# Start-up of the scan stretch: order of the GPSIMD constant set-up, the first two batches' norms and turns, and TensorE filler matmuls

A Trainium2 kernel in Tile, reviewed for correctness before it was run.

## The reference

~~~python
import numpy as np
import jax
import jax.numpy as jnp
def _softmax(x, axis=-1):
    return jax.nn.softmax(x, axis=axis)
def _gelu(x):
    return jax.nn.gelu(x, approximate=True)
def _silu(x):
    return jax.nn.silu(x)
def _sigmoid(x):
    return jax.nn.sigmoid(x)
def _layernorm(x, axis=-1, eps=1e-05):
    m = jnp.mean(x, axis=axis, keepdims=True)
    v = jnp.var(x, axis=axis, keepdims=True)
    return (x - m) / jnp.sqrt(v + eps)
def _scatter_add(tgt, idx, src, axis=0):
    return tgt.at[idx].add(src)
def _segment_sum(src, seg, n):
    return jax.ops.segment_sum(src, seg, n)
kernel_name = 'mk_hybrid_d1_jaxref_r4_c0610b'
def setup_inputs(seed: int=0):
    np.random.seed(seed)
    _w = jnp.asarray
    def _L0_attn_a_setup():
        import jax, jax.numpy as jnp
        import numpy as np
        DECAY = 0.9
        key = jax.random.key(seed)
        ks = jax.random.split(key, 8)
        B, L, d_model = (4, 512, 256)
        d_state = 16
        d_inner = 2 * d_model
        x = jax.random.normal(ks[0], (B, L, d_model), dtype=jnp.float32)
        Win = jax.random.normal(ks[1], (d_model, d_inner), dtype=jnp.float32) / np.sqrt(d_model)
        bin_ = jnp.zeros((d_inner,), dtype=jnp.float32)
        Bp = jax.random.normal(ks[2], (d_inner, d_state), dtype=jnp.float32) * 0.01
        Cp = jax.random.normal(ks[3], (d_state, d_inner), dtype=jnp.float32) * 0.01
        Dp = jnp.ones((d_inner,), dtype=jnp.float32)
        Wout = jax.random.normal(ks[4], (d_inner, d_model), dtype=jnp.float32) / np.sqrt(d_inner)
        bout = jnp.zeros((d_model,), dtype=jnp.float32)
        return {'x': x, 'Win': Win, 'bin_': bin_, 'Bp': Bp, 'Cp': Cp, 'Dp': Dp, 'Wout': Wout, 'bout': bout}
    _L0_attn_a_in = _L0_attn_a_setup()
    def _L0_attn_b_setup():
        import jax, jax.numpy as jnp
        import numpy as np
        B, T, D, H = (1, 1024, 256, 16)
        DK = D // H
        SCALE = 1.0 / float(np.sqrt(DK))
        NEG = -1000000000.0
        key = jax.random.key(seed)
        k1, k2, k3 = jax.random.split(key, 3)
        x = jax.random.normal(k1, (B, T, D), dtype=jnp.float32)
        Wqkv = jax.random.normal(k2, (3 * D, D), dtype=jnp.float32) * 0.02
        Wout = jax.random.normal(k3, (D, D), dtype=jnp.float32) * 0.02
        return {'x': x, 'Wqkv': Wqkv, 'Wout': Wout}
    _L0_attn_b_in = _L0_attn_b_setup()
    def _L0_ffn_setup():
        import jax, jax.numpy as jnp
        import numpy as np
        B, S, D = (1, 512, 256)
        E, F = (16, 256)
        NG, TKG, K = (4, 2, 4)
        NSH = 2
        SCALE = 2.5
        STD = 0.02
        EPG = E // NG
        def _route(x_flat, router_w, bias):
            logits = x_flat.astype(jnp.float32) @ router_w.T
            scores = jax.nn.sigmoid(logits)
            s = scores + bias[None, :]
            sg = s.reshape(-1, NG, EPG)
            group_score = jax.lax.top_k(sg, 2)[0].sum(-1)
            gidx = jax.lax.top_k(group_score, TKG)[1]
            gmask = jnp.sum(jax.nn.one_hot(gidx, NG, dtype=jnp.float32), axis=1) > 0
            emask = jnp.repeat(gmask, EPG, axis=1)
            masked = jnp.where(emask, s, -1.0)
            topk_idx = jax.lax.top_k(masked, K)[1]
            tw = jnp.take_along_axis(scores, topk_idx, axis=1)
            tw = tw / (tw.sum(-1, keepdims=True) + 1e-20)
            tw = tw * SCALE
            return (topk_idx, tw)
        key = jax.random.key(seed)
        ks = jax.random.split(key, 8)
        return {'hidden_states': jax.random.normal(ks[0], (B, S, D), jnp.float32), 'router_w': jax.random.normal(ks[1], (E, D), jnp.float32) * STD, 'bias': jnp.zeros((E,), jnp.float32), 'gate_w': jax.random.normal(ks[2], (E, D, F), jnp.float32) * STD, 'up_w': jax.random.normal(ks[3], (E, D, F), jnp.float32) * STD, 'down_w': jax.random.normal(ks[4], (E, F, D), jnp.float32) * STD, 'sh_gate_w': jax.random.normal(ks[5], (D, NSH * F), jnp.float32) * STD, 'sh_up_w': jax.random.normal(ks[6], (D, NSH * F), jnp.float32) * STD, 'sh_down_w': jax.random.normal(ks[7], (NSH * F, D), jnp.float32) * STD}
    _L0_ffn_in = _L0_ffn_setup()
    _d = {'L0_attn_a_x': _L0_attn_a_in['x'], 'L0_attn_a_Win': _L0_attn_a_in['Win'], 'L0_attn_a_bin_': _L0_attn_a_in['bin_'], 'L0_attn_a_Bp': _L0_attn_a_in['Bp'], 'L0_attn_a_Cp': _L0_attn_a_in['Cp'], 'L0_attn_a_Dp': _L0_attn_a_in['Dp'], 'L0_attn_a_Wout': _L0_attn_a_in['Wout'], 'L0_attn_a_bout': _L0_attn_a_in['bout'], 'L0_attn_b_Wqkv': _L0_attn_b_in['Wqkv'], 'L0_attn_b_Wout': _L0_attn_b_in['Wout'], 'L0_ffn_router_w': _L0_ffn_in['router_w'], 'L0_ffn_bias': _L0_ffn_in['bias'], 'L0_ffn_gate_w': _L0_ffn_in['gate_w'], 'L0_ffn_up_w': _L0_ffn_in['up_w'], 'L0_ffn_down_w': _L0_ffn_in['down_w'], 'L0_ffn_sh_gate_w': _L0_ffn_in['sh_gate_w'], 'L0_ffn_sh_up_w': _L0_ffn_in['sh_up_w'], 'L0_ffn_sh_down_w': _L0_ffn_in['sh_down_w']}
    _x0 = _d['L0_attn_a_x']
    _d['L0_attn_a_x'] = jax.random.normal(jax.random.fold_in(jax.random.key(seed), 1), (8, 512, 256), dtype=_x0.dtype)
    del _x0
    return _d
def reference(L0_attn_a_x, L0_attn_a_Win, L0_attn_a_bin_, L0_attn_a_Bp, L0_attn_a_Cp, L0_attn_a_Dp, L0_attn_a_Wout, L0_attn_a_bout, L0_attn_b_Wqkv, L0_attn_b_Wout, L0_ffn_router_w, L0_ffn_bias, L0_ffn_gate_w, L0_ffn_up_w, L0_ffn_down_w, L0_ffn_sh_gate_w, L0_ffn_sh_up_w, L0_ffn_sh_down_w):
    def _L0_attn_a_ref(x, Win, bin_, Bp, Cp, Dp, Wout, bout):
        import jax, jax.numpy as jnp
        import numpy as np
        DECAY = 0.9
        B, L, _ = x.shape
        d_inner, d_state = Bp.shape
        xi = jax.nn.silu(x @ Win + bin_)
        xt_seq = jnp.swapaxes(xi, 0, 1)
        def step(h, xt):
            h = h * DECAY + xt[:, :, None] * Bp[None, :, :]
            y = jnp.einsum('bij,ji->bi', h, Cp) + Dp * xt
            return (h, y)
        h0 = jnp.zeros((B, d_inner, d_state), dtype=x.dtype)
        _, ys = jax.lax.scan(step, h0, xt_seq)
        y = jnp.swapaxes(ys, 0, 1)
        return y @ Wout + bout
    def _L0_attn_b_ref(x, Wqkv, Wout):
        import jax, jax.numpy as jnp
        import numpy as np
        B, T, D, H = (1, 1024, 256, 16)
        DK = D // H
        SCALE = 1.0 / float(np.sqrt(DK))
        NEG = -1000000000.0
        b, t, d = x.shape
        qkv = jnp.einsum('btd,ed->bte', x, Wqkv)
        qkv = qkv.reshape(b, t, 3, H, DK).transpose(2, 0, 3, 1, 4)
        q, k, v = (qkv[0], qkv[1], qkv[2])
        scores = jnp.einsum('bhtd,bhsd->bhts', q, k) * SCALE
        scores = jnp.clip(scores, -10.0, 10.0)
        mask = jnp.triu(jnp.full((t, t), NEG, dtype=scores.dtype), k=1)
        scores = scores + mask[None, None, :, :]
        attn = jax.nn.softmax(scores, axis=-1)
        out = jnp.einsum('bhts,bhsd->bhtd', attn, v)
        out = out.transpose(0, 2, 1, 3).reshape(b, t, d)
        return jnp.einsum('btd,ed->bte', out, Wout)
    def _L0_ffn_ref(hidden_states, router_w, bias, gate_w, up_w, down_w, sh_gate_w, sh_up_w, sh_down_w):
        import jax, jax.numpy as jnp
        import numpy as np
        B, S, D = (1, 512, 256)
        E, F = (16, 256)
        NG, TKG, K = (4, 2, 4)
        NSH = 2
        SCALE = 2.5
        STD = 0.02
        EPG = E // NG
        def _route(x_flat, router_w, bias):
            logits = x_flat.astype(jnp.float32) @ router_w.T
            scores = jax.nn.sigmoid(logits)
            s = scores + bias[None, :]
            sg = s.reshape(-1, NG, EPG)
            group_score = jax.lax.top_k(sg, 2)[0].sum(-1)
            gidx = jax.lax.top_k(group_score, TKG)[1]
            gmask = jnp.sum(jax.nn.one_hot(gidx, NG, dtype=jnp.float32), axis=1) > 0
            emask = jnp.repeat(gmask, EPG, axis=1)
            masked = jnp.where(emask, s, -1.0)
            topk_idx = jax.lax.top_k(masked, K)[1]
            tw = jnp.take_along_axis(scores, topk_idx, axis=1)
            tw = tw / (tw.sum(-1, keepdims=True) + 1e-20)
            tw = tw * SCALE
            return (topk_idx, tw)
        x = hidden_states.reshape(-1, D)
        topk_idx, tw = _route(x, router_w, bias)
        combine = (jax.nn.one_hot(topk_idx, E, dtype=tw.dtype) * tw[..., None]).sum(1)
        h = jnp.einsum('td,edf->etf', x, gate_w)
        u = jnp.einsum('td,edf->etf', x, up_w)
        y = jnp.einsum('etf,efd->etd', jax.nn.silu(h) * u, down_w)
        routed = jnp.einsum('etd,te->td', y, combine)
        sh = jax.nn.silu(x @ sh_gate_w) * (x @ sh_up_w) @ sh_down_w
        return (routed + sh).reshape(hidden_states.shape)
    x = L0_attn_a_x
    x = x + _L0_attn_a_ref(_layernorm(x, axis=-1), L0_attn_a_Win, L0_attn_a_bin_, L0_attn_a_Bp, L0_attn_a_Cp, L0_attn_a_Dp, L0_attn_a_Wout, L0_attn_a_bout)
    x = x + _L0_ffn_ref(_layernorm(x, axis=-1), L0_ffn_router_w, L0_ffn_bias, L0_ffn_gate_w, L0_ffn_up_w, L0_ffn_down_w, L0_ffn_sh_gate_w, L0_ffn_sh_up_w, L0_ffn_sh_down_w)
    x = x + _L0_attn_b_ref(_layernorm(x, axis=-1), L0_attn_b_Wqkv, L0_attn_b_Wout)
    x = x + _L0_ffn_ref(_layernorm(x, axis=-1), L0_ffn_router_w, L0_ffn_bias, L0_ffn_gate_w, L0_ffn_up_w, L0_ffn_down_w, L0_ffn_sh_gate_w, L0_ffn_sh_up_w, L0_ffn_sh_down_w)
    return x
~~~

## The kernel before

This version passed the check below.

Parts that the change does not touch are left out, as marked.

~~~python
from contextlib import ExitStack, nullcontext
import numpy as np
import concourse.bass as bass
import concourse.tile as tile
from concourse import mybir
from concourse.masks import make_identity
from concourse._compat import with_exitstack
FP = mybir.dt.float32
AF = mybir.ActivationFunctionType
ALU = mybir.AluOpType
AX = mybir.AxisListType
P = 128
SQ = 32
QUAD = P // SQ
B, T, D = 8, 512, 256
NT = T // P
KD = D // P
DI, DS = 512, 16
NI = DI // P
DECAY = 0.9
H, DK = 16, 16
HG = 4
NO = H * DK // P
VC = DK + 1
E, F = 16, 256
NSH = 2
KF = F // P
EG, TKG, TK = 4, 2, 4
EPG = E // EG
ROUTE_SCALE = 2.5
NTOK = B * T
BLK = P
NBLK = (TK * NTOK - E) // BLK + E
REG = NTOK + BLK
LIKELY = TK * NTOK // BLK + E // 2
NROW = E * REG + BLK
SAME = 4
ROW = D + 2 * TK + SAME
HALF = ROW + D
NJ = NTOK // BLK
KEYS = [*((b + 1) * T for b in range(B - 1)), NTOK - T // 2, NTOK]
DONE = [TK * rows // BLK + E - 1 for rows in KEYS]
CAND = NJ * E // P
WEXP = 2 * KD * F + KF * D
I32 = mybir.dt.int32
U32 = mybir.dt.uint32
EPS = 1e-5
CLIP = 10.0
KB, COLS = 9, 6
HALVED = 1597463007.0
PACE = 2
SENT = 4
HELD = 6
AHEAD = 6
BY_PE = 3
IDLE, FIRST = 14, 2
PICKS = 5
ES, QK = 6, 6
ATT_SCALE = 0.25
TOP, LOW = float(np.exp(CLIP)), float(np.exp(-CLIP))
BANKS = [((0,), 4 * P), ((3, 1), 4 * P), ((2,), 2 * P)]
# ... lines 62 to 84 left out
):
    nc = tc.nc
    const = ctx.enter_context(tc.tile_pool(name="const", bufs=1))
    xpool = ctx.enter_context(tc.tile_pool(name="xpool", bufs=3))
    work = ctx.enter_context(tc.tile_pool(name="work", bufs=2))
    small = ctx.enter_context(tc.tile_pool(name="small", bufs=2))
    stage, instead = {}, {}
    def bank(shape, name: str, kind: str = "one"):
        kind = instead.get(kind, kind)
        return stage[kind].tile(shape, FP, tag=kind, name=name)
    def banks_of(**many):
        pools = ExitStack()
        for kind, bufs in many.items():
            stage[kind] = pools.enter_context(
                tc.tile_pool(name=f"ps_{kind}", bufs=bufs, space=bass.MemoryType.PSUM)
            )
        return pools
    dram = ctx.enter_context(tc.tile_pool(name="dram", bufs=1, space=bass.MemoryType.DRAM))
    xg = [dram.tile([NROW, ROW], FP, name=f"xg_{i}") for i in range(2)]
    parts = [[dram.tile([NTOK + BLK, D], FP, name=f"part_{i}_{j}") for j in range(2)] for i in range(2)]
    x_tiles = {}
    def values(name: str):
        return work.tile([P, NT * (H * VC + 32 - VC)], FP, tag="v", name=name)
    def load_x(b: int):
        x_sb = xpool.tile([P, NT, D], FP, tag="x", name=f"x_{b}")
# ... lines 110 to 118 left out
    def load_sum(i: int, b: int, more, known=lambda load: None):
        x_sb = xpool.tile([P, NT, D], FP, tag="x", name=f"x{i}_{b}")
# ... lines 121 to 127 left out
                yield
        return added()
    load_x(0)
    ones = const.tile([P, P], FP, name="ones")
    nc.vector.memset(ones, 1.0)
    neg_half = const.tile([P, NT], FP, name="neg_half")
    nc.vector.memset(neg_half, -0.5)
    ident = const.tile([P, P], FP, name="ident")
    make_identity(nc, ident)
    late = []
    w_scan = const.tile([P, 2 * KD * DI], FP, tag="w_sa", name="w_scan")
    w_in_sb = w_scan[:, 0 : KD * DI].rearrange("p (k i) -> p k i", k=KD)
    nc.scalar.dma_start(out=w_in_sb, in_=w_in.rearrange("(p k) i -> p k i", p=P))
    b_in_sb = const.tile([P, NI], FP, name="b_in_sb")
    nc.gpsimd.dma_start(out=b_in_sb, in_=b_in.rearrange("(c p) -> p c", p=P))
    d_sb = const.tile([P, NI], FP, name="d_sb")
    nc.gpsimd.dma_start(out=d_sb, in_=d_skip.rearrange("(c p) -> p c", p=P))
    bc_parts = work.tile([P, 3, NI, DS], FP, tag="col", name="bc_parts", bufs=COLS)
    bp_sb, cp_sb, bc_all = (bc_parts[:, n] for n in range(3))
    nc.gpsimd.dma_start(out=bp_sb, in_=b_proj.rearrange("(c p) j -> p c j", p=P))
    nc.gpsimd.dma_start(out=cp_sb, in_=c_proj_t.rearrange("(c p) j -> p c j", p=P))
    w_out_sb = w_scan[:, KD * DI :].rearrange("p (c d) -> p c d", c=NI)
    b_out_sb = const.tile([P, D], FP, name="b_out_sb")
    nc.gpsimd.dma_start(out=b_out_sb, in_=b_out.partition_broadcast(P))
    load_x(1)
    nc.sync.dma_start(out=w_out_sb, in_=w_out.rearrange("(c p) d -> p c d", p=P))
    rw_sb = const.tile([P, KD, SQ], FP, name="rw_sb")
    rb_sb = const.tile([P, E], FP, name="rb_sb")
    def load_router():
        nc.gpsimd.memset(rw_sb, 0.0)
        nc.gpsimd.dma_start(out=rw_sb[:, :, 0:E], in_=router_t.rearrange("(p k) e -> p k e", p=P))
        nc.gpsimd.dma_start(out=rb_sb, in_=route_bias.partition_broadcast(P))
    late.append(load_router)
    pending = []
    def by_vector(op, *args):
        pending.append(lambda: tc.keep_in_program_order(op(*args)))
    sg_sb = const.tile([P, KD, NSH * F], FP, name="sg_sb")
    su_sb = const.tile([P, KD, NSH * F], FP, name="su_sb")
    sd_sb = const.tile([P, NSH * KF, D], FP, name="sd_sb")
# ... lines 167 to 174 left out
    w_all = const.tile([P, E * WEXP], FP, name="w_all")
# ... lines 176 to 184 left out
    before = const.tile([P, EG, EG], FP, name="before")
    def make_before():
        nc.gpsimd.memset(before, 1.0)
        nc.gpsimd.affine_select(
            out=before,
            in_=before,
            compare_op=ALU.is_gt,
            fill=0.0,
            base=0,
            pattern=[[1, EG], [-1, EG]],
            channel_multiplier=0,
        )
    late.append(make_before)
    decay = const.tile([P, 1], FP, name="decay")
    nc.vector.memset(decay, DECAY)
    begun = const.tile([P, 1], FP, name="begun")
    nc.scalar.activation(begun, decay, AF.Sigmoid)
    by_vector(nc.vector.tensor_mul, bc_all, bp_sb, cp_sb)
    bc_sb = const.tile([P, NI], FP, name="bc_sb")
    by_vector(nc.vector.tensor_reduce, bc_sb, bc_all, AX.X, ALU.add)
    def load_attention_weights():
        w_att = const.tile([P, KD * 4 * D], FP, tag="w_sa", name="w_att")
# ... lines 207 to 211 left out
    parity = const.tile([P, 2], FP, name="parity")
# ... lines 213 to 215 left out
    causal = const.tile([P, 2, P], FP, name="causal")
    def make_causal():
        nc.gpsimd.memset(causal, TOP)
        nc.gpsimd.affine_select(
            out=causal, in_=causal, compare_op=ALU.is_ge, fill=0.0, base=0, pattern=[[0, 2], [1, P]], channel_multiplier=-1
        )
    late.append(make_causal)
    tri = const.tile([P, P], FP, name="tri")
    def make_tri():
        nc.gpsimd.memset(tri, 1.0)
        nc.gpsimd.affine_select(
            out=tri, in_=tri, compare_op=ALU.is_gt, fill=0.0, base=0, pattern=[[1, P]], channel_multiplier=-1
        )
    late.append(make_tri)
    numbers = const.tile([P, E], FP, name="numbers")
    region = const.tile([P, E], FP, name="region")
    number = const.tile([P, NBLK], FP, name="number")
    def count_up():
        nc.gpsimd.iota(numbers, [[1, E]], base=0, channel_multiplier=0, allow_small_or_imprecise_dtypes=True)
        for e in range(E):
            nc.gpsimd.memset(region[:, e : e + 1], float(e * REG))
        nc.gpsimd.iota(number, [[1, NBLK]], base=1, channel_multiplier=0, allow_small_or_imprecise_dtypes=True)
    late.append(count_up)
    mine = const.tile([P, E], FP, name="mine")
    by_vector(nc.vector.tensor_reduce, mine, ident.rearrange("p (g e) -> p e g", e=E), AX.X, ALU.add)
    groups = const.tile([P, P // E], FP, name="groups")
    by_vector(nc.vector.tensor_reduce, groups, ident.rearrange("p (g e) -> p g e", e=E), AX.X, ALU.add)
    cand_e = const.tile([P, 1], FP, name="cand_e")
    spelled = const.tile([P, E], FP, name="spelled")
    by_vector(nc.vector.tensor_mul, spelled, mine, numbers)
    by_vector(nc.vector.tensor_reduce, cand_e, spelled, AX.X, ALU.add)
    cand_j = const.tile([P, CAND], FP, name="cand_j")
    by_vector(nc.vector.tensor_mul, spelled[:, 0 : P // E], groups, numbers[:, 0 : P // E])
    by_vector(nc.vector.tensor_reduce, cand_j[:, 0:1], spelled[:, 0 : P // E], AX.X, ALU.add)
    for c in range(1, CAND):
        by_vector(nc.vector.tensor_scalar, cand_j[:, c : c + 1], cand_j[:, 0:1], float(c * (P // E)), None, ALU.add)
    below = const.tile([P, E], FP, name="below")
    by_vector(nc.vector.tensor_scalar, below, numbers, cand_e, None, ALU.is_lt)
    cand_at = const.tile([P, 2, CAND], FP, name="cand_at")
    by_vector(nc.vector.tensor_scalar, cand_at[:, 1, :], cand_j, float(BLK), None, ALU.mult)
    for c in range(CAND):
        by_vector(nc.vector.tensor_scalar, cand_at[:, 0, c : c + 1], cand_e, float(WEXP), None, ALU.mult)
        by_vector(
            nc.vector.scalar_tensor_tensor, cand_at[:, 1, c : c + 1], cand_e, float(REG), cand_at[:, 1, c : c + 1], ALU.mult, ALU.add
        )
    zeros = const.tile([P, ROW], FP, name="zeros")
    def make_zeros():
        nc.gpsimd.memset(zeros, 0.0)
        nc.gpsimd.iota(zeros[:, D + 2 * TK :].bitcast(I32), [[0, SAME]], base=NTOK, channel_multiplier=1)
    late.insert(0, make_zeros)
    later = [lambda e=e: load_expert(e) for e in range(E)]
    for i in range(2):
        later.append(
            lambda i=i: free(f"xg{i}", nc.sync.dma_start(out=xg[i][E * REG :, :], in_=zeros))
        )
        for j in range(2):
            later.append(lambda i=i, j=j: nc.sync.dma_start(out=parts[i][j][NTOK:, :], in_=zeros[:, 0:D]))
    shares = B - 2
    class Piece:
        def __init__(self, columns: int, steps):
            self.columns, self.steps = columns, steps
    def behind(*pieces):
        def steps():
            for piece in pieces:
                yield from piece.steps
        return Piece(sum(piece.columns for piece in pieces), steps())
    def beside(*pieces):
        def steps():
            done = dict.fromkeys(range(len(pieces)), 0)
            while done:
# ... lines 286 to 289 left out
                else:
                    done[k] += step
                    yield step
        return Piece(sum(piece.columns for piece in pieces), steps())
    def timed(steps, *places):
        def scaled():
# ... lines 296 to 300 left out
            for _ in steps:
                pass
        return Piece(1, scaled())
    def spread(first: float, last: float, many: int):
        return [first + (last - first) * k / many for k in range(many)]
    def some(steps, many: int):
        for _ in range(many):
            yield next(steps)
    def issue(piece):
        for _ in piece.steps:
            pass
    wide = []
    def turned(src, tag: str, into, copies, home=None, past=None):
        rows = src()
        if home is None:
            dst = work.tile([P, KD, T], FP, tag="kb4", name=f"xT_{tag}", bufs=KB)
        else:
            dst = home(f"xT_{tag}")
        into(dst)
        for k in range(KD):
            pt = bank([P, NT, P], f"pt_{tag}_{k}")
            for t in range(NT):
                with tc.issue_after(past[-1].ins) if past else nullcontext():
                    nc.tensor.transpose(pt[:, t, :], rows[:, t, :].rearrange("p (q k) -> p k q", k=KD)[:, k], ident)
            flat = pt.rearrange("p t q -> p (t q)")
            copies[k](dst[:, k, :], flat)
            yield T // 2
    def by_shares(src, tag: str, into, into_rows: bool):
        rows = src()
        through = dram.tile([T, D], FP, name=f"through_{tag}")
# ... lines 331 to 338 left out
        dst = work.tile([P, KD, T], FP, tag="kb4", name=f"xT_{tag}", bufs=KB)
# ... lines 340 to 346 left out
        yield 0
    by_both = (nc.scalar.copy, nc.vector.tensor_copy)
    by_scalar = (nc.scalar.copy, nc.scalar.copy)
    def normed(b: int, tag: str, place, by_vector: bool = False, pinned: bool = False, past=lambda: None):
        keep = tc.keep_in_program_order if pinned else lambda made: made
        x_sb = x_tiles[b]
        stats = small.tile([P, NT, 6], FP, tag="stats", name=f"stats_{tag}")
        mv = small.tile([P, NT, 2], FP, tag="mv", name=f"mv_{tag}")
        for t in range(NT):
            keep(nc.vector.bn_stats(stats[:, t, :], x_sb[:, t, :]))
            keep(nc.vector.bn_aggr(mv[:, t, :], stats[:, t, :]))
            yield
        rstd = small.tile([P, NT], FP, tag="rstd", name=f"rstd_{tag}")
        if by_vector:
            var = small.tile([P, NT], FP, tag="var", name=f"var_{tag}", bufs=1)
            keep(nc.vector.tensor_scalar(var, mv[:, :, 1], EPS, None, ALU.add))
            bits = small.tile([P, NT], I32, tag="bits", name=f"bits_{tag}", bufs=1)
            keep(nc.vector.tensor_scalar(bits, var.bitcast(I32), 1, None, ALU.logical_shift_right))
            keep(nc.vector.tensor_scalar(rstd.bitcast(I32), bits, -1.0, HALVED, ALU.mult, ALU.add))
            off = small.tile([P, NT], FP, tag="off", name=f"off_{tag}", bufs=1)
            for _ in range(3):
                keep(nc.vector.tensor_mul(off, rstd, rstd))
                keep(nc.vector.scalar_tensor_tensor(off, off, -0.5, var, ALU.mult, ALU.mult))
                keep(nc.vector.scalar_tensor_tensor(rstd, off, 1.5, rstd, ALU.add, ALU.mult))
            yield
        else:
            nc.vector.tensor_scalar(rstd, mv[:, :, 1], EPS, None, ALU.add)
            nc.gpsimd.tensor_tensor(rstd, rstd, neg_half, ALU.pow)
        xn = place()
        for t in range(NT):
            with tc.issue_after(past().ins) if past() is not None else nullcontext():
                keep(
                    nc.vector.tensor_scalar(
                        xn[:, t, :], x_sb[:, t, :], mv[:, t, 0:1], rstd[:, t : t + 1], ALU.subtract, ALU.mult
                    )
                )
            yield
    def kb4(name: str):
        return work.tile([P, NT, D], FP, tag="kb4", name=name, bufs=KB)
    def add_projection(b: int, lhs_of, w_sb, n: int, tag: str):
        x_sb = x_tiles[b]
        for half in range(2):
            py = bank([P, 2, D], f"py_{tag}_{half}")
            for j in range(2):
                t = 2 * half + j
                for c in range(n):
                    nc.tensor.matmul(
                        py[:, j, :],
                        lhsT=lhs_of(c)[:, t * P : (t + 1) * P],
# ... lines 396 to 402 left out
    class Scan:
        mixture, ahead, copies, turns = 0, 1, by_scalar, (0.75, 0.79)
        early = 0
        norms, scores, choose = (0.08, 0.2, 0.32, 0.4), (0.53, 0.57, 0.65, 0.69), (0.71, 0.97)
        last_rows, last_scores = (0.26, 0.33), (0.43, 0.46)
        def load(self, b: int):
            if b + 1 < B and b > 0:
                with tc.issue_after(load_x(b + 1).ins):
                    for load in later[b - 1 :: shares]:
                        load()
        def end(self):
            pass
        def project(self, b: int, xnT):
            def steps():
                x_sb = x_tiles[b]
                for t in range(NT):
                    nc.gpsimd.tensor_add(x_sb[:, t, :], x_sb[:, t, :], b_out_sb)
                    yield 1
            return xnT, Piece(NT, steps())
        def main(self, b: int, xnT):
            tag = f"s{b}"
            def steps():
                y_sb = []
                for c in range(NI):
                    pz = bank([P, T], f"pz_{tag}_{c}")
                    for k in range(KD):
                        nc.tensor.matmul(
                            pz,
                            lhsT=w_in_sb[:, k, c * P : (c + 1) * P],
# ... lines 432 to 436 left out
                    xi = work.tile([P, T], FP, tag="col", name=f"xi_{tag}_{c}", bufs=COLS)
                    nc.scalar.activation(xi, pz, AF.Sigmoid, bias=bias)
                    nc.vector.scalar_tensor_tensor(xi, pz, bias, xi, ALU.add, ALU.mult)
                    state = work.tile([P, T], FP, tag="col", name=f"state_{tag}_{c}", bufs=COLS)
                    nc.vector.tensor_tensor_scan(state, decay.to_broadcast([P, T]), xi, 0.0, ALU.mult, ALU.add)
                    nc.scalar.mul(xi, xi, d_sb[:, c : c + 1])
                    if c % 2 == 0:
                        y_sb.append(work.tile([P, 2, T], FP, tag="kb4", name=f"y_{tag}_{c}", bufs=KB))
# ... lines 445 to 449 left out
                yield from add_projection(b, lambda c: y_sb[c // 2][:, c % 2, :], w_out_sb, NI, tag)
            return Piece((KD + 1) * NI * T + NT * NI * D, steps())
    def kept(values, rows: int, n: int, most: int, tag: str):
        sel = small.tile([P, rows, n], FP, tag=f"sel{n}", name=f"sel_{tag}")
        step = min(rows, T // (n * n))
        for r in range(0, rows, step):
# ... lines 456 to 459 left out
            gt = work.tile([P, step, n, n], FP, tag="col", name=f"gt_{tag}_{r}", bufs=COLS)
            eq = work.tile([P, step, n, n], FP, tag="col", name=f"eq_{tag}_{r}", bufs=COLS)
# ... lines 462 to 465 left out
            nc.vector.tensor_reduce(sel[:, r : r + step, :], gt, AX.X, ALU.add)
        nc.vector.tensor_scalar(sel, sel, float(most), None, ALU.is_lt)
        return sel
    counts = [region, region]
    gained = {}
    every = [small.tile([P, len(KEYS), E], FP, tag="every", name=f"every_{i}", bufs=1) for i in range(2)]
    class Route:
        def __init__(self, i: int, b: int, copies):
            self.i, self.b, self.tag, self.copies = i, b, f"m{i}_{b}", copies
            self.held = {}
            self.rest = choices(i, b, self.tag, self.held, b < B - 1)
        def place(self):
            rows = work.tile([P, NT, ROW], FP, tag="rows", name=f"sorted_{self.tag}")
            tc.keep_in_program_order(
                nc.gpsimd.iota(
                    rows[:, :, D + 2 * TK :].bitcast(I32), [[P, NT], [0, SAME]], base=self.b * T, channel_multiplier=1
                )
# ... lines 483 to 503 left out
    def logits(i: int, b: int, tag: str, held):
# ... lines 505 to 518 left out
        turned_pl = work.tile([P, NT, SQ], FP, tag="col", name=f"logit_{tag}", bufs=COLS)
        nc.vector.transpose(turned_pl, pl)
        pl = turned_pl[:, :, 0:E]
        score = small.tile([P, NT, E], FP, tag="score", name=f"score_{tag}")
# ... lines 523 to 529 left out
    def choices(i: int, b: int, tag: str, held, paced: bool):
        rows, score = held["rows"], held["score"]
        s = small.tile([P, NT, E], FP, tag="s", name=f"s_{tag}")
        nc.vector.tensor_add(s, score, rb_sb.unsqueeze(1).to_broadcast([P, NT, E]))
        s4 = s.rearrange("p t (g i) -> p (t g) i", i=EPG)
        hi = small.tile([P, NT * EG, 2], FP, tag="hi", name=f"hi_{tag}")
        lo = small.tile([P, NT * EG, 2], FP, tag="lo", name=f"lo_{tag}")
        nc.vector.tensor_tensor(hi, s4[:, :, 0:2], s4[:, :, 2:4], ALU.max)
        nc.vector.tensor_tensor(lo, s4[:, :, 0:2], s4[:, :, 2:4], ALU.min)
        top = small.tile([P, NT * EG, 3], FP, tag="top", name=f"top_{tag}")
# ... lines 540 to 543 left out
        group = small.tile([P, NT, EG], FP, tag="group", name=f"group_{tag}")
# ... lines 545 to 551 left out
        best = small.tile([P, NT, 8], FP, tag="best", name=f"best_{tag}")
        which = small.tile([P, NT, 8], U32, tag="which", name=f"which_{tag}")
# ... lines 554 to 561 left out
        pick = work.tile(shape, FP, tag="col", name=f"pick_{tag}", bufs=COLS)
# ... lines 563 to 569 left out
        sel = small.tile([P, NT, E], FP, tag="sel", name=f"sel_{tag}")
# ... lines 571 to 577 left out
        row = small.tile([P, NT + 1, E], FP, tag="row", name=f"row_{tag}", bufs=3)
# ... lines 579 to 582 left out
        where = small.tile([P, NT, E], FP, tag="where", name=f"where_{tag}", bufs=1)
# ... lines 584 to 589 left out
        def of_choices(values, tag: str):
            found = work.tile(shape, FP, tag="col", name=f"found_{tag}", bufs=COLS)
# ... lines 592 to 596 left out
            got = small.tile([P, NT, TK], FP, tag="choices", name=f"choices_{tag}")
            nc.vector.tensor_reduce(got, found, AX.X, ALU.add)
            return got
        slots = small.tile([P, NT * TK], U32, tag="slots", name=f"slots_{tag}")
# ... lines 601 to 605 left out
        den = small.tile([P, NT], FP, tag="den", name=f"den_{tag}")
# ... lines 607 to 637 left out
    def behind_of(made, other):
        tc.add_manual_dep(
# ... lines 640 to 643 left out
        )
    def free(group: str, made):
        tc.declare_no_dep(made.ins, group=group, reason="rows of their own")
        tc.add_to_no_dep_group(group, made.ins)
    def blocks(i: int, table):
        tag = f"b{i}"
        ends = small.tile([1, E], I32, tag="ends", name=f"ends_{tag}", bufs=1)
# ... lines 651 to 662 left out
        def wide_tile(name: str, rows: int, of=FP):
            flat = work.tile([P, T], of, tag="col", name=f"{name}_{tag}", bufs=COLS)
# ... lines 665 to 674 left out
        ends = small.tile([P, 3, keys + 1], FP, tag="block_ends", name=f"block_ends_{tag}", bufs=1)
# ... lines 676 to 678 left out
        many = small.tile([1, 1], I32, tag="many", name=f"many_{tag}", bufs=1)
# ... lines 680 to 693 left out
        among, here = (
            work.tile(shape, FP, tag="col", name=f"{name}_{tag}", bufs=COLS) for name in ("among", "here")
# ... lines 696 to 703 left out
        at = small.tile([P, CAND], FP, tag="at", name=f"at_{tag}", bufs=1)
# ... lines 705 to 707 left out
        chosen = work.tile(shape, FP, tag="kb4", name=f"chosen_{tag}", bufs=KB)
# ... lines 709 to 720 left out
        expert = small.tile([P, NBLK], FP, tag="expert", name=f"expert_{tag}", bufs=1)
        nc.scalar.copy(expert, pe)
        lines = work.tile([1, 2, NBLK], I32, tag="col", name=f"lines_{tag}", bufs=COLS)
        for which in range(2):
# ... lines 725 to 731 left out
            else:
                behind_all = small.tile([1, NBLK], FP, tag="spare", name=f"spare_{tag}", bufs=1)
# ... lines 734 to 739 left out
    def routed(i: int, table, beside):
        weight_at, row_at, expert, many = table
        ACT, DVE = mybir.EngineType.Activation, mybir.EngineType.DVE
        PE, SP = mybir.EngineType.PE, mybir.EngineType.SP
# ... lines 744 to 767 left out
        def load(n: int):
            if n not in held:
                places(n)
            if n < 2:
                rows = work.tile([P, NT, ROW], FP, tag="rows", name=f"rows_{i}_{n}")
                rows = rows.rearrange("p t c -> p (t c)")[:, 0:HALF]
            else:
                if n % 2 == 0:
                    pairs[:] = [work.tile([P, 2, HALF], FP, tag="kb4", name=f"rows_{i}_{n}", bufs=KB)]
# ... lines 777 to 788 left out
        def fetch(n: int):
            if n == 0:
                both = xpool.tile([P, NT, D], FP, tag="x", name=f"both_{i}").rearrange("p t d -> p (t d)")
            for half, (copy, name) in enumerate(((nc.scalar.copy, "gate"), (nc.vector.tensor_copy, "up"))):
# ... lines 793 to 795 left out
                else:
                    here = work.tile([P, KD * F], FP, tag="col", name=f"{name}_{i}_{n}", bufs=COLS)
                with tc.issue_after(turns[n - 1].ins) if n == 1 else nullcontext():
                    copy(here, w_all[:, bass.ds(held[n][0] + half * KD * F, KD * F)])
                held[n].append(here)
        def turn(n: int):
            rows = held[n][2]
            xT = rows[:, ROW : ROW + D]
# ... lines 804 to 814 left out
        def up(n: int):
# ... lines 816 to 833 left out
            gain = small.tile([P, TK + 1], FP, tag="gain", name=f"gain_{i}_{n}", bufs=4)
# ... lines 835 to 871 left out
        def run(first: int, last: int):
# ... lines 873 to 882 left out
            primed = small.tile([P, 1], FP, tag="primed", name=f"primed_{i}_{first}", bufs=1)
# ... lines 884 to 910 left out
    def shared_experts(i: int, b: int, xnT_of, tanh: bool):
        tag = f"m{i}_{b}"
        def steps():
            xnT = xnT_of()
            acts = []
            for n in range(NSH):
                _, g_sb, u_sb, _ = shared[n]
                act = work.tile([P, KF, T], FP, tag="kb4", name=f"act_{tag}_{n}", bufs=KB)
                acts.append(act)
                for f in range(KF):
# ... lines 921 to 934 left out
                    sig = work.tile([P, T], FP, tag="col", name=f"sig_{tag}_{n}_{f}", bufs=COLS)
# ... lines 936 to 963 left out
    spots = {"es": [0, ES, 0], "qk": [ES, QK, 0]}
    def spot(kind: str, rows: int):
        first, many, n = spots[kind]
        spots[kind][2] = (n + 1) % many
        at = first_expert * WEXP + (first + n) * NT * D
        return w_all[:, at : at + NT * D].rearrange("p (a b) -> p a b", a=rows)
    class Attention:
# ... lines 971 to 977 left out
        def load(self, b: int):
            return load_sum(0, b, kb4(f"more0_{b}"))
        def project(self, b: int, xnT):
            tag = f"a{b}"
            q_sb = spot("qk", NO)
# ... lines 983 to 1021 left out
        def main(self, b: int, made):
# ... lines 1023 to 1025 left out
            def weights(o: int, w: int, i: int, at):
                tiles, cols = BANKS[i]
                ps, es = [], []
                for two in range(2):
# ... lines 1030 to 1033 left out
                    else:
                        es.append(work.tile([P, 2, cols], FP, tag="col", name=f"es_{name}", bufs=COLS))
# ... lines 1036 to 1065 left out
            def mix(o: int, w: int, i: int, at):
                if i == 0:
                    at["po"] = bank([P, T], f"po_{tag}_{o}_{w}")
                for c in BANKS[i][0]:
                    for j in range(HG):
                        h = 8 * o + 2 * j + w
                        nc.tensor.matmul(
                            at["po"][32 * j : 32 * j + 32, c * P : T],
                            lhsT=v_sb[:, c, h * VC : h * VC + 32],
# ... lines 1075 to 1080 left out
            def share(o: int, w: int, at):
                tr = work.tile([P, T // SQ, SQ], FP, tag="col", name=f"tr_{tag}_{o}_{w}", bufs=COLS)
                nc.vector.transpose(tr.rearrange("p q c -> p (q c)"), at["po"])
                rec = small.tile([P, T // SQ], FP, tag="rec", name=f"rec_{tag}_{o}_{w}")
# ... lines 1085 to 1093 left out
            def steps():
                held["oT"] = work.tile([P, NO, T], FP, tag="kb4", name=f"oT_{tag}", bufs=KB)
# ... lines 1096 to 1115 left out
                yield from add_projection(b, lambda c: held["oT"][:, c, :], wo_sb, KD, tag)
            return Piece(2 * NO * 2 * NT * T + NT * KD * D, steps())
    ready = {}
    def prepared(b: int):
        first = DONE[b]
        def free_home(kind: str, name: str):
            if kind == "v":
                return values(name)[:, 0 : NT * D].rearrange("p (t d) -> p t d", t=NT)
            return work.tile([P, NT, ROW], FP, tag="rows", name=name)
# ... lines 1125 to 1131 left out
        def add():
            for _ in held["added"]:
                pass
            steps.append(normed(b, f"l1_{b}", place, by_vector=True))
        def step(many: int):
            for _ in range(many):
                next(steps[-1], None)
        def turn():
            def home(name: str):
                tile = free_home("rows", name)
                return tile.rearrange("p t c -> p (t c)")[:, 0 : KD * T].rearrange("p (k q) -> p k q", k=KD)
            steps.append(turned(lambda: held["xn"], f"l1_{b}", lambda xnT: ready.update({b: xnT}), by_both, home))
        plan = [begin, add, lambda: step(NT), lambda: step(1), lambda: step(NT + 1)]
        after = {}
        for at, do in zip((4, 12, 13, 14, 15), plan):
            after.setdefault(first + at, []).append(do)
        for at, do in zip((16, 16, 17), (turn, lambda: step(1), lambda: step(2))):
            after.setdefault(first + at, []).append(do)
        return after
    def stretch(layer):
        i = layer.mixture
        xT, xn, made, routes, sends = {}, {}, {}, {}, []
        def norm(b: int, first: bool = False):
# ... lines 1155 to 1157 left out
            return normed(b, f"l{i}_{b}", place, False, first)
        def turn(b: int, copies=layer.copies):
            if i == 1 and b >= layer.ahead:
                return by_shares(lambda: xn.pop(b), f"l{i}_{b}", lambda xnT: xT.update({b: xnT}), True)
            return turned(lambda: xn.pop(b), f"l{i}_{b}", lambda xnT: xT.update({b: xnT}), copies)
        def project(b: int):
            made[b], piece = layer.project(b, xT.pop(b))
            return piece
        def store(b: int):
            nc.sync.dma_start(out=rows_of(parts[i][0], b), in_=x_tiles[b])
        def experts(b: int):
            return shared_experts(i, b, lambda: routes.pop(b).held["xnT"], i == 1)
        if i == 0:
            idle = bank([P, P], "idle")
            for _ in range(IDLE):
                nc.tensor.matmul(idle, lhsT=ones, rhs=ones, start=True, stop=True)
        for b in range(layer.ahead):
            if b < layer.early:
                xT[b] = ready.pop(b)
            else:
                layer.load(b)
                first = i == 0 and b == 0
                issue(Piece(0, norm(b, first)))
                issue(Piece(0, turn(b, by_both if first else layer.copies)))
            if b == 0 and i == 1:
                issue(project(b))
        def first_two():
            second = norm(1, True)
            issue(Piece(0, some(second, NT)))
            for _ in range(2):
                pending.pop(0)()
            issue(Piece(0, second))
            for make in late:
                make()
            layer.load(1)
            load_shared()
            issue(project(0))
            main = layer.main(0, made.pop(0))
            issue(Piece(0, some(main.steps, FIRST)))
            issue(Piece(0, turn(1, by_both)))
            issue(Piece(0, some(main.steps, NI - FIRST)))
            issue(project(1))
            second = layer.main(1, made.pop(1))
            issue(Piece(0, some(second.steps, NI)))
            issue(main)
            return Piece(second.columns - NI * KD * T, second.steps)
        def start_route(b: int):
            routes[b] = Route(i, b, layer.copies)
            store(b)
            return routes[b]
        begun = None
        if layer.mixture == 0:
            begun = first_two()
        for b in range(1 if begun else 0, B):
            pieces = [begun or layer.main(b, made.pop(b))]
            begun = None
            nxt, last = b + layer.ahead, b == B - 1
            scores, choose, turns = layer.scores, layer.choose, layer.turns
            if i == 0 and b == 1:
                scores, choose, turns = (0.95, 0.955, 0.97, 0.975), (0.98, 0.99), (0.96, 0.965)
            fill = []
            if layer.ahead > 1 and not last:
                fill.append(project(b + 1))
            if b > 1:
                shared_sum = experts(b - 2)
                if last:
                    each = shared_sum.columns // 12
                    rest = Piece((12 - HELD) * each, shared_sum.steps)
                    many = HELD * each if layer.mixture else HELD * each * 3 // 2
                    shared_sum = Piece(many, some(shared_sum.steps, HELD))
                fill.append(shared_sum)
                pieces.append(timed(sends.pop(), 0.1, 0.14, 0.18, *spread(0.22, 0.66 if last else 0.86, NT * TK)))
            if fill:
                pieces.append(behind(*fill))
            if b > 0:
                r = start_route(b - 1)
                if last:
                    pieces.append(timed(r.norm(), *spread(0.0, 0.12, NT), *spread(*layer.last_rows, NT)))
                else:
                    first, then, rows, full = layer.norms
                    pieces.append(timed(r.norm(), *spread(first, then, NT), *spread(rows, full, NT)))
                sends.append(r.rest)
                if last:
                    pieces += [
                        timed(r.scores(), *layer.last_scores, *spread(0.5, 0.56, NT)),
                        timed(some(r.rest, PICKS), *spread(0.57, 0.67, PICKS - 1), 0.76),
                        timed(some(r.rest, 3 + SENT), 0.79, 0.81, 0.83, *spread(0.85, 1.0, SENT)),
# ... lines 1245 to 1250 left out
            if nxt < B:
                added = layer.load(nxt)
                if added is not None:
                    pieces.append(timed(added, 0.24, 0.28))
                pieces += [
                    timed(norm(nxt), *spread(0.32, 0.44, NT), *spread(0.56, 0.64, NT)),
                    timed(turn(nxt), *turns),
                ]
            issue(beside(*pieces))
            if layer.ahead == 1 and nxt < B:
                issue(project(nxt))
            if i == 0 and b == 2:
                for make in pending:
                    make()
        layer.end()
        r = start_route(B - 1)
        chain = 3 + PICKS
        issue(
            beside(
                behind(rest, experts(B - 2)),
                timed(r.norm(by_vector=True), *spread(0.0, 0.05, 2 * NT)),
                timed(sends.pop(), *spread(0.0, 0.5, NT * TK - SENT)),
                timed(r.scores(), 0.2, 0.22, *spread(0.28, 0.33, NT)),
# ... lines 1274 to 1276 left out
        table = []
        issue(
            beside(
                experts(B - 1),
# ... lines 1281 to 1284 left out
        return table
    with banks_of(one=8):
        table = stretch(Scan())
        wqkv_sb, wo_sb = load_attention_weights()
    with banks_of(big0=2, big1=2, misc=2, y=2):
        instead["one"] = "misc"
        routed(0, table, {**prepared(0), **prepared(1)})
        del instead["one"]
    with banks_of(one=4, pair=2):
        table = stretch(Attention())
    with banks_of(big0=2, big1=2, misc=2, y=2):
        def rows_at(of, first: int, many: int):
            return of[first : first + many, :].rearrange("(p t) d -> p t d", p=P)
        def load_both(first: int, many: int, both, queues=(nc.sync, nc.sync)):
            return [
                queue.dma_start(out=both[j], in_=rows_at(parts[1][j], first, many)) for j, queue in enumerate(queues)
            ]
        def add_up(first: int, many: int, both):
            tc.keep_in_program_order(nc.vector.tensor_add(both[0], both[0], both[1]))
            nc.sync.dma_start(out=rows_at(out.rearrange("b t d -> (b t) d"), first, many), in_=both[0])
        def homes(b: int):
            other = values(f"sum_{b}_1")[:, 0 : NT * D].rearrange("p (t d) -> p t d", t=NT)
            return xpool.tile([P, NT, D], FP, tag="x", name=f"sum_{b}_0"), other
# ... lines 1308 to 1327 left out
_INS = [
# ... lines 1329 to 1347 left out
def kernel(**inputs):
# ... lines 1349 to 1353 left out
    for name, turned in _INS:
# ... lines 1355 to 1357 left out
        args.append(nc.dram_tensor(f"in_{name}_dram", a.shape, mybir.dt.from_np(a.dtype), kind="ExternalInput").ap())
    args.append(nc.dram_tensor("out_0_dram", (B, T, D), FP, kind="ExternalOutput").ap())
# ... lines 1360 to 1364 left out
~~~

## The change

The change shortens the head of the first stretch by keeping GPSIMD free for the power step that batch 1's norm waits for. The three counting constants are made by iota at once, and `region` takes one iota in place of sixteen memsets. The other deferred constants and batch 0's bias adds are queued behind that power instruction with `issue_after`. Both early turns now copy through ScalarE alone, and a `keep_busy` helper issues filler matmuls at the head and between the first two batches so that TensorE's clock stays up.

~~~diff
--- before.py
+++ after.py
@@ -133,9 +133,9 @@
     neg_half = const.tile([P, NT], FP, name="neg_half")
     nc.vector.memset(neg_half, -0.5)
     ident = const.tile([P, P], FP, name="ident")
     make_identity(nc, ident)
-    late = []
+    late, powers = [], {}
     w_scan = const.tile([P, 2 * KD * DI], FP, tag="w_sa", name="w_scan")
     w_in_sb = w_scan[:, 0 : KD * DI].rearrange("p (k i) -> p k i", k=KD)
     nc.scalar.dma_start(out=w_in_sb, in_=w_in.rearrange("(p k) i -> p k i", p=P))
     b_in_sb = const.tile([P, NI], FP, name="b_in_sb")
@@ -227,16 +227,13 @@
             out=tri, in_=tri, compare_op=ALU.is_gt, fill=0.0, base=0, pattern=[[1, P]], channel_multiplier=-1
         )
     late.append(make_tri)
     numbers = const.tile([P, E], FP, name="numbers")
+    nc.gpsimd.iota(numbers, [[1, E]], base=0, channel_multiplier=0, allow_small_or_imprecise_dtypes=True)
     region = const.tile([P, E], FP, name="region")
+    nc.gpsimd.iota(region, [[REG, E]], base=0, channel_multiplier=0, allow_small_or_imprecise_dtypes=True)
     number = const.tile([P, NBLK], FP, name="number")
-    def count_up():
-        nc.gpsimd.iota(numbers, [[1, E]], base=0, channel_multiplier=0, allow_small_or_imprecise_dtypes=True)
-        for e in range(E):
-            nc.gpsimd.memset(region[:, e : e + 1], float(e * REG))
-        nc.gpsimd.iota(number, [[1, NBLK]], base=1, channel_multiplier=0, allow_small_or_imprecise_dtypes=True)
-    late.append(count_up)
+    nc.gpsimd.iota(number, [[1, NBLK]], base=1, channel_multiplier=0, allow_small_or_imprecise_dtypes=True)
     mine = const.tile([P, E], FP, name="mine")
     by_vector(nc.vector.tensor_reduce, mine, ident.rearrange("p (g e) -> p e g", e=E), AX.X, ALU.add)
     groups = const.tile([P, P // E], FP, name="groups")
     by_vector(nc.vector.tensor_reduce, groups, ident.rearrange("p (g e) -> p g e", e=E), AX.X, ALU.add)
@@ -308,8 +305,12 @@
             yield next(steps)
     def issue(piece):
         for _ in piece.steps:
             pass
+    def keep_busy(many: int, name: str):
+        idle = bank([P, P], f"idle_{name}")
+        for _ in range(many):
+            nc.tensor.matmul(idle, lhsT=ones, rhs=ones, start=True, stop=True)
     wide = []
     def turned(src, tag: str, into, copies, home=None, past=None):
         rows = src()
         if home is None:
@@ -369,10 +370,10 @@
                 keep(nc.vector.scalar_tensor_tensor(off, off, -0.5, var, ALU.mult, ALU.mult))
                 keep(nc.vector.scalar_tensor_tensor(rstd, off, 1.5, rstd, ALU.add, ALU.mult))
             yield
         else:
-            nc.vector.tensor_scalar(rstd, mv[:, :, 1], EPS, None, ALU.add)
-            nc.gpsimd.tensor_tensor(rstd, rstd, neg_half, ALU.pow)
+            keep(nc.vector.tensor_scalar(rstd, mv[:, :, 1], EPS, None, ALU.add))
+            powers[tag] = nc.gpsimd.tensor_tensor(rstd, rstd, neg_half, ALU.pow)
         xn = place()
         for t in range(NT):
             with tc.issue_after(past().ins) if past() is not None else nullcontext():
                 keep(
@@ -1167,40 +1168,40 @@
             nc.sync.dma_start(out=rows_of(parts[i][0], b), in_=x_tiles[b])
         def experts(b: int):
             return shared_experts(i, b, lambda: routes.pop(b).held["xnT"], i == 1)
         if i == 0:
-            idle = bank([P, P], "idle")
-            for _ in range(IDLE):
-                nc.tensor.matmul(idle, lhsT=ones, rhs=ones, start=True, stop=True)
+            keep_busy(IDLE, "head")
         for b in range(layer.ahead):
             if b < layer.early:
                 xT[b] = ready.pop(b)
             else:
                 layer.load(b)
                 first = i == 0 and b == 0
                 issue(Piece(0, norm(b, first)))
-                issue(Piece(0, turn(b, by_both if first else layer.copies)))
+                issue(Piece(0, turn(b)))
             if b == 0 and i == 1:
                 issue(project(b))
         def first_two():
             second = norm(1, True)
             issue(Piece(0, some(second, NT)))
             for _ in range(2):
                 pending.pop(0)()
             issue(Piece(0, second))
-            for make in late:
-                make()
             layer.load(1)
             load_shared()
-            issue(project(0))
+            with tc.issue_after(powers["l0_1"].ins):
+                for make in late:
+                    make()
+                issue(project(0))
             main = layer.main(0, made.pop(0))
             issue(Piece(0, some(main.steps, FIRST)))
-            issue(Piece(0, turn(1, by_both)))
+            issue(Piece(0, turn(1)))
             issue(Piece(0, some(main.steps, NI - FIRST)))
             issue(project(1))
             second = layer.main(1, made.pop(1))
             issue(Piece(0, some(second.steps, NI)))
             issue(main)
+            keep_busy(5, "between")
             return Piece(second.columns - NI * KD * T, second.steps)
         def start_route(b: int):
             routes[b] = Route(i, b, layer.copies)
             store(b)
~~~

## The check

The check is the build for the chip, then a run in the instruction-level simulator with its race detector on. The run must end, and the outputs must be finite and agree with the reference within bounds. The ways it can end:

A. it passes
B. a data race: two accesses to the same memory (SBUF, PSUM or DRAM) that nothing orders, a PSUM bank conflict among them
C. a semaphore race: a wait that different increments can meet, or an increment or clear that is not ordered with a wait and can change what the wait sees
D. deadlock or hang: instructions wait on each other for ever, whether the build finds the cycle, the simulator stops, or the run times out
E. NaN or inf turns up in an output or on the way
F. wrong values: finite, but they differ from the reference by more than the check allows
G. a read of memory that was never written or still holds another tile's data, or an access out of bounds
H. the build refuses the kernel: no space, an operand or instruction that the hardware rules do not allow, or a check of the builder such as low-precision accumulation
I. the chip stops the program with an error

## The review, before the run

**Order of the deferred constants against their readers (least trust).** Previously `first_two` ran `for make in late: make()` and then `layer.load(1)`. Now `layer.load(1)` and `load_shared()` come first, and the `late` list runs afterwards under `tc.issue_after(powers["l0_1"].ins)`. The question is whether `load(1)` reads anything that `late` writes.

`Scan.load(1)` passes `b + 1 < B and b > 0`, so it runs `later[b - 1 :: shares]`. With `shares = B - 2 = 6`, that is `later[0::6]`.
- `later` holds 16 expert loads at indices 0 to 15.
- For i = 0 it then holds `xg[0]` at 16, `parts[0][0]` at 17 and `parts[0][1]` at 18.
- For i = 1 it holds 19, 20 and 21. The length is 22.
- The slice takes indices 0, 6, 12 and 18.

Index 18 is `nc.sync.dma_start(out=parts[i][j][NTOK:, :], in_=zeros[:, 0:D])` with i = 0, j = 1. Its source `zeros` is written only by `make_zeros`, which is placed by `late.insert(0, make_zeros)` and has not run yet.

In traced order the DMA is therefore the first access to `zeros`, and the memset follows it. Dependencies follow traced order, so the memset becomes a write after a read and no edge can put it first. `issue_after(load_x(2).ins)` orders only the sync queue, and the new `issue_after` orders only GPSIMD work. Neither repairs the order.

The tile has no writer and no slot when it is read. Either the framework objects, or the DMA copies never-written bytes (NaN) into the 128 spare rows of `parts[0][1]`. Those rows may never reach an output, so a late value check might miss it, but the read itself is illegal. If the framework reports this in another form, it could appear as a build refusal, a slot deadlock or a NaN.

The other `zeros` readers in `later` are indices 16, 17, 19, 20 and 21. They belong to `load(5)`, `load(6)`, `load(2)`, `load(3)` and `load(4)`, all after `late`, so they are safe.

**The iota constants.** `region` uses step REG = 4224, and its largest value is 15 × 4224 = 63360, exact in fp32 and equal to the old memsets. `numbers` and `number` are unchanged and only move earlier. Their readers in `pending` and in routing still come later.

**`powers["l0_1"]`.** `norm(1, True)` gives the tag `l0_1`. `some(second, NT)` stops at the fourth yield, and `issue(Piece(0, second))` then runs past the power instruction. The key exists when it is read.

**NoSync edges.** The power instruction waits for VectorE statistics of batch 1, which wait for `load_x(1)`. None of these waits for the `late` work or for `project(0)`. `main(0)` needs the bias adds only when it adds its projection. No cycle appears.

**Pinned variance step.** `keep(...)` around the `tensor_scalar` adds VectorE program order only. The GPSIMD power still depends on it through `rstd`.

**PSUM.** `keep_busy` takes one `one` bank out of 8. Each filler matmul has `start=True, stop=True`, runs on one engine and has no reader, as the old idle block did. The Trainium skill's PSUM page says a first matmul clears the written bits of the whole bank in the quadrants it writes, but this bank holds nothing else. `idle_between` is first written after `issue(main)`, when the earlier banks can drain.

**Turns.** `by_scalar` copies PSUM to SBUF on ScalarE, with the same shapes and the same destination. Only timing changes.

**`load_shared()` before `late`.** Its body is not shown. It probably loads only the shared weights, so it is a small residual doubt.

Chances: A 8%, B 3%, C 1%, D 6%, E 9%, F 1%, G 64%, H 7%, I 1%.

Forecast: G.

## The result

The version read memory that it had not written, or went out of bounds.

~~~text
RuntimeError: Attempt to read data for sbuf tensor zeros_131 (id: 39) accessed memory that's uninitialized
~~~

## The repair

A later version passed the same check. Against the failing version:

~~~diff
--- before.py
+++ after.py
@@ -1180,23 +1180,24 @@
                 issue(Piece(0, turn(b)))
             if b == 0 and i == 1:
                 issue(project(b))
         def first_two():
             second = norm(1, True)
             issue(Piece(0, some(second, NT)))
             for _ in range(2):
                 pending.pop(0)()
             issue(Piece(0, second))
+            with tc.issue_after(powers["l0_1"].ins):
+                for make in late:
+                    make()
             layer.load(1)
             load_shared()
             with tc.issue_after(powers["l0_1"].ins):
-                for make in late:
-                    make()
                 issue(project(0))
             main = layer.main(0, made.pop(0))
             issue(Piece(0, some(main.steps, FIRST)))
             issue(Piece(0, turn(1)))
             issue(Piece(0, some(main.steps, NI - FIRST)))
             issue(project(1))
             second = layer.main(1, made.pop(1))
             issue(Piece(0, some(second.steps, NI)))
             issue(main)
~~~

## Which parts matter

Each of these was run through the same check:

- only the part of the repair at lines 1189 to 1189 (from `layer.load(1)`) of the failing version: passed the check
- only the part of the repair at lines 1192 to 1193 (from `for make in late:`) of the failing version: was refused by the build ("  line 1359, in kernel: with tile.TileContext(nc) as tc:")

## Why

The message names the tensor: `zeros_131`. In the code shown, `zeros` has one place that writes it, `make_zeros`, with `nc.gpsimd.memset(zeros, 0.0)` followed by an iota over the columns from `D + 2 * TK`. That function is not called where it is defined. It is put at the head of a list by `late.insert(0, make_zeros)` and runs only when `first_two` walks `late`.

The readers of `zeros` in the code shown are also deferred. They sit in `later`, which holds 16 expert loads (indices 0 to 15) and then three DMAs for each of two mixtures:

- 16: `xg[0]`; 17: `parts[0][0]`; 18: `parts[0][1]`
- 19: `xg[1]`; 20: `parts[1][0]`; 21: `parts[1][1]`

`Scan.load(b)` runs `later[b - 1 :: shares]` with `shares = B - 2`, which is 6. `load(0)` runs nothing, because of `b > 0`. `load(1)` runs indices 0, 6, 12 and 18. Index 18 is `nc.sync.dma_start(out=parts[i][j][NTOK:, :], in_=zeros[:, 0:D])` with i = 0 and j = 1. The other five readers fall in `load(2)` to `load(6)`, issued later.

Before the change, `for make in late:` stood ahead of `layer.load(1)`, so the memset was traced first and the DMA depended on it. The change put `layer.load(1)` and `load_shared()` first. The DMA became the first traced access to `zeros`, with no earlier write to depend on, and the memset became a later write over bytes being read. Nothing could then place the memset ahead of the DMA. `issue_after(load_x(b + 1).ins)` ties the DMA only to another load, and `issue_after(powers["l0_1"].ins)` only holds the deferred work back.

The repair has two parts, and the runs separate them. Inserting the `with` and the `late` loop before `layer.load(1)` passes on its own, even though `late` then runs twice. That insertion is the cure: the memset is again traced before the DMA, so a true read-after-write dependency exists. It does not merely silence the check, and the new `issue_after` still holds the GPSIMD work behind the power instruction.

Deleting the old loop alone means `late` never runs, so in the code shown `zeros` and the other deferred constants have no writer. The build refuses that version; the line shown of its message is `with tile.TileContext(nc) as tc:`. The deletion therefore only removes the second run of `late`.

The iota constants, `keep_busy`, the ScalarE-only turns and the pinned `tensor_scalar` are unchanged by the repair and present in the passing version. They are not the cause.

Three points stay open. The message does not name the reading instruction; index 18 follows from the count. The body of `load_shared` is left out, and no run moves `late` ahead of `layer.load(1)` and `load_shared()` separately. The shown part of the build's refusal gives no reason.

## On a chip

Harm is possible, but this was not run: nothing in the code shown would stop the DMA from copying whatever SBUF held into the 128 spare rows `parts[0][1][NTOK:, :]`. Whether those rows reach an output depends on lines left out above, so the wrong order of the copy rests on the code while its effect on the results rests on nothing shown.

## The review in hindsight

The review found the fault. The deciding step was to expand the slice rather than trust the name `load`: "The slice takes indices 0, 6, 12 and 18", followed by identifying index 18 as a read of `zeros` and `make_zeros` as its only writer. It also saw that neither `issue_after` could supply the missing order.

One statement named two things that were missing: "The tile has no writer and no slot when it is read." The missing writer is right, since the memset is traced only later, as the review said. The message does not settle the missing slot: the tool reported a read of uninitialized memory in a named SBUF tensor. The review named a deadlock and a build refusal as other forms the same fault might take. The build refusal did occur, but only in the partial repair where `late` never runs at all.

The doubt about `load_shared()` was fairly marked as residual, since its body is left out.

## What to carry to other kernels

When a change moves a list of deferred set-up calls, expand every other deferred list that now runs before it, with real indices, and look for readers of what the moved calls write. A dependency tracker that follows traced order cannot make a later write precede an earlier read. An ordering hint such as `issue_after` delays work; it does not replace tracing the writer first.
